# A change to a kernel

A Trainium2 kernel in Tile for eight cores. Each change is traced through the code before it is run; then its result is given, and at the end why.

## The inputs

From the reference program:

~~~python
kernel_name = 'mk_cond_resid_d2_seqx_r2_c152d2'
~~~

The reference program's inputs, by name, type and shape, before any split over the cores:

~~~text
x: bfloat16 [4, 1024, 1024]
fside_BxSx1_0: bfloat16 [4, 1024, 1]
cond_2048: bfloat16 [4, 1024]
L1_cond_W_emb: bfloat16 [1024, 2048]
L1_cond_b_emb: bfloat16 [2048]
L1_cond_g_norm: bfloat16 [1024]
L1_cond_W_qkv: bfloat16 [1024, 3072]
L1_cond_g_q: bfloat16 [64]
L1_cond_g_k: bfloat16 [64]
L1_cond_W_out: bfloat16 [1024, 1024]
~~~

## The kernel

This version passes the check below.

~~~python
import numpy as np
import concourse.bass as bass
import concourse.tile as tile
from concourse import mybir
from concourse.libnrt import (
    PhysicalAddress,
    get_dma_mask_from_physical,
    logical_to_physical_core_id,
)
from concourse.masks import make_identity
F32 = mybir.dt.float32
BF16 = mybir.dt.bfloat16
AF = mybir.ActivationFunctionType
ALU = mybir.AluOpType
AX = mybir.AxisListType
P = 128
K_TOP = 10240
SAMPLE_TARGET = 2340
GRID_S = [0.5 / 4096, 0.72 / 4096, 0.88 / 4096, 1.04 / 4096, 1.3 / 4096, 1.8 / 4096]
GRID_E = [0.84, 0.89, 0.925, 0.96, 1.0]
GRID_2 = [0.994, 0.997, 1.0, 1.003, 1.006]
GRID_3 = [0.9988, 0.9994, 1.0, 1.0006, 1.0012]
PAIR = ("core_a", "core_b")
ALL = ("core_a", "core_b", "hbm")
def input_shard_spec():
    return {
        "x": (PAIR, None, None),
        "fside_BxSx1_0": (PAIR, None, None),
        "L1_cond_W_emb": (None, ALL),
        "L1_cond_b_emb": (ALL,),
    }
def _peer(arm, rank):
    lg = arm.logical - arm.logical % 8 + rank
    phys = logical_to_physical_core_id(lg, arm.pa.node_id, trn_type="TRN2")
    pa = PhysicalAddress.from_phys(phys, arm.pa.node_id)
    return pa, get_dma_mask_from_physical(arm.pa.phys, phys)
def kernel(tc, ins, outs):
    nc = tc.nc
    from contextlib import ExitStack
    with ExitStack() as es:
        _body(es, tc, nc, ins, outs[0])
def _body(es, tc, nc, ins, out):
    x, fs, cond = ins["x"], ins["fside_BxSx1_0"], ins["cond_2048"]
    w_emb, b_emb = ins["L1_cond_W_emb"], ins["L1_cond_b_emb"]
    w_qkv, w_out = ins["L1_cond_W_qkv"], ins["L1_cond_W_out"]
    g_norm, g_q, g_k = ins["L1_cond_g_norm"], ins["L1_cond_g_q"], ins["L1_cond_g_k"]
    cst = es.enter_context(tc.sbuf_pool(name="cst", bufs=1))
    wts = es.enter_context(tc.sbuf_pool(name="wts", bufs=1))
    big = es.enter_context(tc.sbuf_pool(name="big", bufs=1))
    sm = es.enter_context(tc.sbuf_pool(name="sm", bufs=4))
    al = es.enter_context(tc.sbuf_pool(name="al", bufs=1))
    wk = es.enter_context(tc.sbuf_pool(name="wk", bufs=2))
    pmm = es.enter_context(tc.psum_pool(name="pmm", bufs=2))
    pss = es.enter_context(tc.psum_pool(name="pss", bufs=5))
    pso = es.enter_context(tc.psum_pool(name="pso", bufs=1))
    dram = es.enter_context(tc.tile_pool(name="dram", bufs=1, space=bass.MemoryType.DRAM))
    pid = nc.partition_id()
    batch = pid // 2
    half = pid % 2
    nc.scalar.preload_act_table_set("natural_log_exp_and_others")
    ident = cst.tile([P, P], BF16, name="ident")
    make_identity(nc, ident[:])
    ident_f = cst.tile([P, P], F32, name="ident_f")
    make_identity(nc, ident_f[:])
    ones_f = cst.tile([P, P], F32, name="ones_f")
    nc.gpsimd.memset(ones_f[:], 1.0)
    half_f = cst.tile([P, P], F32, name="half_f")
    nc.gpsimd.memset(half_f[:], 0.5)
    bones = cst.tile([P, P], BF16, name="bones")
    nc.gpsimd.memset(bones[:], 0.0)
    nc.gpsimd.memset(bones[0:64, 0:64], 1.0)
    nc.gpsimd.memset(bones[64:128, 64:128], 1.0)
    eps = cst.tile([P, 1], F32, name="eps")
    nc.gpsimd.memset(eps[:], 1e-6)
    neg = cst.tile([P, P], F32, name="neg")
    nc.gpsimd.memset(neg[:], -3.0e38)
    own0 = half * 512
    oth0 = 512 - half * 512
    xt = big.tile([P, 4, 1024], BF16, name="xt")
    st = cst.tile([P, 4], BF16, name="st")
    trow = cst.tile([P, 1024], BF16, name="trow")
    for r in range(4):
        nc.sync.dma_start(out=xt[:, r, :], in_=x[0, bass.ds(own0 + r * P, P), :])
        if r == 0:
            nc.scalar.dma_start(out=trow[:], in_=cond[bass.ds(batch, 1), :].to_broadcast([P, 1024]))
    nc.scalar.dma_start(out=st[:], in_=fs[0, bass.ds(own0, 512), :].rearrange("(r p) o -> p (r o)", p=P))
    wemb_t = al.tile([P, 8, 256], BF16, name="wemb_t", offset=40960)
    cond_t = cst.tile([4, 1024], BF16, name="cond_t")
    nc.scalar.dma_start(out=cond_t[:], in_=cond[:, :])
    nc.scalar.dma_start(out=wemb_t[:], in_=w_emb.rearrange("(k p) n -> p k n", p=P))
    bemb_t = cst.tile([4, 256], BF16, name="bemb_t")
    nc.scalar.dma_start(out=bemb_t[:], in_=b_emb.rearrange("(o n) -> o n", o=1).to_broadcast([4, 256]))
    eye4 = nc.inline_tensor(np.eye(4, dtype=np.float32), name="eye4")
    bsel = cst.tile([4, 1], F32, name="bsel")
    nc.scalar.dma_start(out=bsel[:], in_=eye4[bass.ds(batch, 1), :].rearrange("o b -> b o"))
    gn = cst.tile([P, 8], BF16, name="gn")
    nc.scalar.dma_start(out=gn[:], in_=g_norm.rearrange("(k p) -> p k", p=P))
    gqk = cst.tile([P, 2], BF16, name="gqk")
    for j, g in enumerate((g_q, g_k)):
        for i in range(2):
            nc.scalar.dma_start(out=gqk[64 * i : 64 * i + 64, j : j + 1], in_=g.rearrange("(p o) -> p o", o=1))
    consts = nc.inline_tensor(np.tile(np.concatenate([np.array(GRID_S + GRID_E + GRID_2 + GRID_3, dtype=np.float32), np.arange(1, 9, dtype=np.float32)]), (P, 1)), name="consts")
    gr = cst.tile([P, len(GRID_S) + len(GRID_E) + len(GRID_2) + len(GRID_3) + 8], F32, name="gr")
    nc.scalar.dma_start(out=gr[:], in_=consts[:, :])
    wqkv_t = wts.tile([P, 8, 3072], BF16, name="wqkv_t")
    wv = w_qkv.rearrange("(k p) n -> p k n", p=P)
    for part in (1, 2, 0):
        nc.sync.dma_start(out=wqkv_t[:, :, part * 1024 : part * 1024 + 1024], in_=wv[:, :, part * 1024 : part * 1024 + 1024])
    wout_t = wts.tile([P, 8, 1024], BF16, name="wout_t")
    nc.sync.dma_start(out=wout_t[:], in_=w_out.rearrange("(k p) n -> p k n", p=P))
    gg = cst.tile([P, 1], F32, name="gg")
    nc.vector.tensor_scalar(gg[:], gqk[:, 0:1], gqk[:, 1:2], None, ALU.mult)
    nc.vector.tensor_scalar(gg[:], gg[:], 0.125, None, ALU.mult)
    ss_mine = cst.tile([4, 256], F32, name="ss_mine")
    ss_all = cst.tile([4, 8, 256], F32, name="ss_all")
    samp = cst.tile([P, 2, 128], F32, name="samp")
    cand = cst.tile([P, 2, 132], F32, name="cand")
    k_peer = big.tile([P, 8, 512], BF16, name="k_peer")
    v_own = big.tile([P, 4, 16, 65], BF16, name="v_own")
    v_peer = big.tile([P, 4, 16, 65], BF16, name="v_peer")
    recv = dram.tile([7, 512, 1024], BF16, name="recv")
    nc.gpsimd.memset(v_own[:, :, :, 64:65], 1.0)
    cc = es.enter_context(
        tc.collective(
            replica_groups=[list(range(8))],
            shared_outs=[ss_all[:], samp[:, 1, :], cand[:, 1, :], k_peer[:], v_peer[:], recv[:]],
            sems=6,
        )
    )
    s_ss, s_k, s_v, s_o, s_smp, s_cand = cc.sems
    def swap(dst, src, sem):
        for arm in tc.SwitchCoreId([mybir.EngineType.Pool], n=128):
            pa, mask = _peer(arm, (arm.logical % 8) ^ 1)
            cc.remote_dma(dst, src, remote_sem=sem, pid=pa.pnc, routing_id=pa.rid, dma_engine_mask=mask)
            cc.wait_inc(sem, mask.bit_count(), acquire=[dst])
    v = al.tile([P, 4, 1024], F32, name="v", offset=0)
    exs = [al.tile([P, 1024], F32, name=f"ex{i}", offset=16384 + 4096 * i) for i in range(2)]
    sqs = [al.tile([P, 1024], BF16, name=f"sq{i}", offset=40960 + 2048 * i) for i in range(2)]
    ws = [al.tile([P, 1024], F32, name=f"w{i}", offset=24576 + 4096 * i) for i in range(3)]
    junk_a = al.tile([P, 1024], BF16, name="junk_a", offset=36864)
    junk_v = al.tile([P, 256], F32, name="junk_v", offset=38912)
    def gate_values(xr, sr, vr, base, ex):
        m1 = wk.tile([P, 512], BF16, name="m1", bufs=1)
        nc.vector.tensor_max(m1[:], xr[:, 0:512], xr[:, 512:1024])
        m2 = wk.tile([P, 256], BF16, name="m2", bufs=1)
        nc.vector.tensor_max(m2[:], m1[:, 0:256], m1[:, 256:512])
        m3 = wk.tile([P, 128], BF16, name="m3", bufs=1)
        nc.vector.tensor_max(m3[:], m2[:, 0:128], m2[:, 128:256])
        nmx = sm.tile([P, 1], F32, name="nmx")
        nc.vector.tensor_reduce(nmx[:], m3[:], AX.X, ALU.max, negate=True)
        ssum = sm.tile([P, 1], F32, name="ssum")
        nc.scalar.activation(ex[:], xr, AF.Exp, bias=nmx[:], accum_out=ssum[:])
        ci = sm.tile([P, 1], F32, name="ci")
        nc.vector.reciprocal(ci[:], ssum[:])
        nc.vector.tensor_scalar(ci[:], ci[:], sr, 1.0 / 32.0, ALU.mult, ALU.mult)
        nc.vector.scalar_tensor_tensor(vr, ex[:], ci[:], trow[:], ALU.mult, ALU.mult)
        nc.vector.copy_predicated(vr[:, bass.ds(base, P)], ident_f[:].bitcast(mybir.dt.uint32), neg[:])
    for r in range(4):
        gate_values(xt[:, r, :], st[:, r : r + 1], v[:, r, :], own0 + r * P, exs[r % 2])
        for j in range(4):
            c0 = 256 * r + 64 * j
            nc.vector.max(samp[:, 0, (4 * r + j) * 8 : (4 * r + j) * 8 + 8], v[:, r, c0 : c0 + 64])
    swap(samp[:, 1, :], samp[:, 0, :], s_smp)
    def count_grid(data, tg, n, nd):
        cnt = sm.tile([P, 8], F32, name="cnt")
        ntg = sm.tile([P, 8], F32, name="ntg")
        nc.vector.tensor_scalar(ntg[:, nd:n], tg[:, nd:n], -1.0, None, ALU.mult)
        for g in range(n):
            if g < nd:
                nc.vector.tensor_scalar(junk_v[:].rearrange("p (a b) -> p a b", a=2), data, tg[:, g : g + 1], None, ALU.is_ge, ALU.add, accum_out=cnt[:, g : g + 1])
            else:
                nc.scalar.activation(junk_a[:, 0:256].rearrange("p (a b) -> p a b", a=2), data, AF.Sign, bias=ntg[:, g : g + 1], accum_out=cnt[:, g : g + 1])
        nc.vector.tensor_scalar(cnt[:, nd:n], cnt[:, nd:n], 0.5, 128.0, ALU.mult, ALU.add)
        c_ps = pmm.tile([P, 8], F32, tag="mm", name="c_ps")
        nc.tensor.matmul(c_ps[:, 0:n], lhsT=ones_f[:], rhs=cnt[:, 0:n], start=True, stop=True)
        return c_ps
    def interp(tg, c_ps, n, target, sub):
        num = sm.tile([P, 8], F32, name="num")
        nc.vector.tensor_scalar(num[:, 0:n], c_ps[:, 0:n], target, sub, ALU.subtract, ALU.add)
        den = sm.tile([P, 8], F32, name="den")
        nc.vector.tensor_sub(den[:, 0 : n - 1], num[:, 0 : n - 1], num[:, 1:n])
        nc.vector.tensor_scalar(den[:, 0 : n - 1], den[:, 0 : n - 1], 1.0, None, ALU.max)
        nc.vector.reciprocal(den[:, 0 : n - 1], den[:, 0 : n - 1])
        nc.vector.tensor_mul(num[:, 0 : n - 1], num[:, 0 : n - 1], den[:, 0 : n - 1])
        nc.vector.tensor_scalar(num[:, 0 : n - 1], num[:, 0 : n - 1], 0.0, 1.0, ALU.max, ALU.min)
        dt_ = sm.tile([P, 8], F32, name="dt_")
        nc.vector.tensor_sub(dt_[:, 0 : n - 1], tg[:, 1:n], tg[:, 0 : n - 1])
        acc = sm.tile([P, 1], F32, name="acc")
        nc.vector.scalar_tensor_tensor(den[:, 0 : n - 1], num[:, 0 : n - 1], 1.0, dt_[:, 0 : n - 1], ALU.mult, ALU.mult, accum_out=acc[:])
        t = sm.tile([P, 1], F32, name="t")
        nc.vector.tensor_add(t[:], acc[:], tg[:, 0:1])
        return t
    def grid(base, off, n):
        tg = sm.tile([P, 8], F32, name="tg")
        nc.vector.tensor_scalar(tg[:, 0:n], gr[:, off : off + n], base[:], None, ALU.mult)
        return tg
    et_ps = pmm.tile([P, 8, 4], BF16, tag="mm", name="et_ps")
    for k in range(8):
        nc.tensor.transpose(et_ps[:, k, :], cond_t[:, k * P : k * P + P], ident[0:4, 0:4])
    embT = cst.tile([P, 8, 4], BF16, name="embT")
    nc.vector.tensor_copy(embT[:], et_ps[:])
    ss_ps = pmm.tile([4, 256], F32, tag="mm", name="ss_ps")
    for k in range(8):
        nc.tensor.matmul(ss_ps[:], lhsT=embT[:, k, :], rhs=wemb_t[:, k, :], start=k == 0, stop=k == 7)
    nc.vector.tensor_add(ss_mine[:], ss_ps[:], bemb_t[:])
    inc = cc.remote_dma_broadcast_einops(ss_all[:], ss_mine[:], remote_sem=s_ss, repeat="R p f -> S p R f")
    cc.wait_inc(s_ss, inc, acquire=[ss_all[:]])
    sst_ps = pmm.tile([P, 16], F32, tag="mm", name="sst_ps")
    for j in range(16):
        nc.tensor.matmul(sst_ps[:, j : j + 1], lhsT=ss_all[:, j // 2, (j % 2) * P : (j % 2) * P + P], rhs=bsel[:], start=True, stop=True)
    a_t = cst.tile([P, 8], F32, name="a_t")
    b_t = cst.tile([P, 8], F32, name="b_t")
    nc.vector.scalar_tensor_tensor(a_t[:], sst_ps[:, 0:8], 1.0, gn[:], ALU.add, ALU.mult)
    nc.vector.tensor_copy(b_t[:], sst_ps[:, 8:16])
    sv = samp[:].rearrange("p a (s e) -> p a s e", e=8)
    sg = sm.tile([P, 1], F32, name="sg")
    nc.vector.tensor_reduce(sg[:], sv[:, :, :, 0], AX.XY, ALU.add)
    t0_ps = pmm.tile([P, 1], F32, tag="mm", name="t0_ps")
    nc.tensor.matmul(t0_ps[:], lhsT=ones_f[:], rhs=sg[:], start=True, stop=True)
    n = len(GRID_S)
    tg = grid(t0_ps, 0, n)
    t_hi = interp(tg, count_grid(samp[:], tg, n, 4), n, float(SAMPLE_TARGET), 0.0)
    nt_hi = sm.tile([P, 1], F32, name="nt_hi")
    nc.vector.tensor_scalar(nt_hi[:], t_hi[:], -1.0, None, ALU.mult)
    for i, r in enumerate((3, 0, 1, 2)):
        w = ws[i % 3]
        if r == 3:
            w = ws[2]
            nc.gpsimd.tensor_scalar(w[:], v[:, r, :], t_hi[:], None, ALU.is_lt)
            nc.gpsimd.tensor_mul(w[:], w[:], v[:, r, :])
        else:
            w = ws[r % 2]
            nc.vector.scalar_tensor_tensor(w[:], v[:, r, :], t_hi[:], v[:, r, :], ALU.is_lt, ALU.mult)
        nc.scalar.activation(junk_a[:], v[:, r, :], AF.Sign, bias=nt_hi[:], accum_out=cand[:, 0, 128 + r : 129 + r])
        if r != 3:
            for j in range(4):
                nc.vector.max(cand[:, 0, (4 * r + j) * 8 : (4 * r + j) * 8 + 8], w[:, 256 * j : 256 * j + 256])
    for j in range(4):
        nc.vector.max(cand[:, 0, (12 + j) * 8 : (12 + j) * 8 + 8], ws[2][:, 256 * j : 256 * j + 256])
    swap(cand[:, 1, :], cand[:, 0, :], s_cand)
    sg2 = sm.tile([P, 1], F32, name="sg2")
    nc.vector.tensor_reduce(sg2[:], cand[:, :, 128:132], AX.XY, ALU.add)
    m_ps = pmm.tile([P, 1], F32, tag="mm", name="m_ps")
    nc.tensor.matmul(m_ps[:], lhsT=half_f[:], rhs=sg2[:], start=True, stop=True)
    rank = sm.tile([P, 1], F32, name="rank")
    nc.vector.tensor_scalar(rank[:], m_ps[:], -1.0, float(K_TOP - 524288), ALU.mult, ALU.add)
    E = cand[:, :, 0:128]
    off = len(GRID_S)
    t_e = t_hi
    for gi, gd in enumerate((GRID_E, GRID_2, GRID_3)):
        n = len(gd)
        tg = grid(t_e, off, n)
        off += n
        t_e = interp(tg, count_grid(E, tg, n, 3), n, rank[:], 4.5 if gi == 2 else 0.0)
    c2 = sm.tile([P, 1], F32, name="c2")
    w2 = wk.tile([P, 2, 128], F32, name="w2", bufs=1)
    nc.vector.tensor_scalar(w2[:], E, t_e[:], None, ALU.is_ge, ALU.add, accum_out=c2[:])
    c2_ps = pmm.tile([P, 1], F32, tag="mm", name="c2_ps")
    nc.tensor.matmul(c2_ps[:], lhsT=ones_f[:], rhs=c2[:], start=True, stop=True)
    nc.vector.scalar_tensor_tensor(w2[:], E, t_e[:], E, ALU.is_lt, ALU.mult)
    top = sm.tile([P, 8], F32, name="top")
    nc.vector.max(top[:], w2[:].rearrange("p a b -> p (a b)"))
    f_ps = pss.tile([P, 3, P], F32, tag="s", name="f_ps")
    for j in range(3):
        nc.tensor.matmul(f_ps[:, j, :], lhsT=top[:, j : j + 1].to_broadcast([P, P]), rhs=ident_f[:], start=True, stop=True)
    srt = sm.tile([P, 8], F32, name="srt")
    nc.vector.max(srt[:], f_ps[:].rearrange("p a b -> p (a b)"))
    mm = sm.tile([P, 1], F32, name="mm")
    nc.vector.tensor_sub(mm[:], rank[:], c2_ps[:])
    sel = sm.tile([P, 8], F32, name="sel")
    thr = cst.tile([P, 1], F32, name="thr")
    nc.vector.scalar_tensor_tensor(sel[:], gr[:, off : off + 8], mm[:], srt[:], ALU.is_equal, ALU.mult, accum_out=thr[:])
    chk = sm.tile([P, 2], F32, name="chk")
    nc.vector.tensor_scalar(w2[:], E, thr[:], None, ALU.is_ge, ALU.add, accum_out=chk[:, 0:1])
    j16 = sm.tile([P, 2, 16], F32, name="j16")
    cv = E.rearrange("p a (s e) -> p a s e", e=8)
    nc.vector.tensor_scalar(j16[:], cv[:, :, :, 7], thr[:], None, ALU.is_ge, ALU.add, accum_out=chk[:, 1:2])
    k_ps = pmm.tile([P, 2], F32, tag="mm", name="k_ps")
    nc.tensor.matmul(k_ps[:], lhsT=ones_f[:], rhs=chk[:], start=True, stop=True)
    bad = sm.tile([P, 3], F32, name="bad")
    nc.vector.tensor_scalar(bad[:, 0:1], k_ps[:, 0:1], rank[:], None, ALU.not_equal)
    nc.vector.tensor_scalar(bad[:, 1:2], thr[:], 0.0, None, ALU.is_le)
    nc.vector.tensor_copy(bad[:, 2:3], k_ps[:, 1:2])
    badi = cst.tile([P, 1], mybir.dt.int32, name="badi")
    bads = sm.tile([P, 1], F32, name="bads")
    nc.vector.tensor_reduce(bads[:], bad[:], AX.X, ALU.add)
    nc.vector.tensor_copy(badi[:], bads[:])
    xp = big.tile([P, 4, 1024], F32, name="xp")
    xn = big.tile([P, 4, 1024], BF16, name="xn")
    xnT = al.tile([P, 8, 512], BF16, name="xnT", offset=16384)
    k_own = al.tile([P, 8, 512], BF16, name="k_own", offset=0)
    qT = al.tile([P, 8, 512], BF16, name="qT", offset=8192)
    def norm_rows():
        for r in range(4):
            nc.vector.scalar_tensor_tensor(xp[:, r, :], v[:, r, :], thr[:], xt[:, r, :], ALU.is_ge, ALU.add)
            sq = sqs[r % 2]
            ms = sm.tile([P, 1], F32, name="ms")
            nc.scalar.activation(sq[:], xp[:, r, :], AF.Square, accum_out=ms[:])
            rs = sm.tile([P, 1], F32, name="rs")
            nc.scalar.activation(rs[:], ms[:], AF.Ln, bias=eps[:], scale=1.0 / 1024)
            nc.scalar.activation(rs[:], rs[:], AF.Exp, scale=-0.5)
            nc.vector.tensor_scalar(xn[:, r, :], xp[:, r, :], rs[:], None, ALU.mult)
    norm_rows()
    flag = nc.values_load(badi[0:1, 0:1], min_val=0, max_val=1 << 24)
    with tc.If(flag != 0):
        vp = al.tile([P, 4, 1024], F32, name="vp", offset=24576)
        sp_ = sm.tile([P, 4], BF16, name="sp_")
        nc.sync.dma_start(out=sp_[:], in_=fs[0, bass.ds(oth0, 512), :].rearrange("(r p) o -> p (r o)", p=P))
        for r in range(4):
            xq = sqs[0]
            nc.sync.dma_start(out=xq[:], in_=x[0, bass.ds(oth0 + r * P, P), :])
            gate_values(xq[:], sp_[:, r : r + 1], vp[:, r, :], oth0 + r * P, exs[0])
        mx = sm.tile([P, 2], F32, name="mx")
        nc.vector.tensor_reduce(mx[:, 0:1], trow[:], AX.X, ALU.max, apply_absolute_value=True)
        sa = sm.tile([P, 8], F32, name="sa")
        nc.vector.tensor_copy(sa[:, 0:4], st[:])
        nc.vector.tensor_copy(sa[:, 4:8], sp_[:])
        nc.vector.tensor_reduce(mx[:, 1:2], sa[:], AX.X, ALU.max, apply_absolute_value=True)
        b_ps = pmm.tile([P, 1], F32, tag="mm", name="b_ps")
        nc.tensor.matmul(b_ps[:], lhsT=ones_f[:], rhs=mx[:, 1:2], start=True, stop=True)
        hi = cst.tile([P, 1], F32, name="hi")
        nc.vector.tensor_scalar(hi[:], b_ps[:], mx[:, 0:1], None, ALU.mult)
        nc.vector.tensor_scalar(thr[:], hi[:], -1.0, None, ALU.mult)
        with tc.For_i(0, 52, 1):
            mid = sm.tile([P, 1], F32, name="mid")
            nc.vector.tensor_scalar(mid[:], thr[:], hi[:], 0.5, ALU.add, ALU.mult)
            bcn = sm.tile([P, 2], F32, name="bcn")
            for j, src in enumerate((v, vp)):
                nc.vector.tensor_scalar(xn[:], src[:], mid[:], None, ALU.is_ge, ALU.add, accum_out=bcn[:, j : j + 1])
            bc_ps = pmm.tile([P, 1], F32, tag="mm", name="bc_ps")
            for j in range(2):
                nc.tensor.matmul(bc_ps[:], lhsT=ones_f[:], rhs=bcn[:, j : j + 1], start=j == 0, stop=j == 1)
            ge = sm.tile([P, 2], F32, name="ge")
            nc.vector.tensor_scalar(ge[:, 0:1], bc_ps[:], float(K_TOP), None, ALU.is_ge)
            nc.vector.tensor_scalar(ge[:, 1:2], bc_ps[:], float(K_TOP), None, ALU.is_lt)
            nc.vector.copy_predicated(thr[:], ge[:, 0:1].bitcast(mybir.dt.uint32), mid[:])
            nc.vector.copy_predicated(hi[:], ge[:, 1:2].bitcast(mybir.dt.uint32), mid[:])
        norm_rows()
    for k in range(8):
        nc.gpsimd.tensor_add(wout_t[:, k, k * P : k * P + P], wout_t[:, k, k * P : k * P + P], ident[:])
    for k in range(8):
        tp = pmm.tile([P, 512], BF16, tag="mm", name="tp")
        for r in range(4):
            nc.tensor.transpose(tp[:, r * P : r * P + P], xn[:, r, k * P : k * P + P], ident[:])
        nc.vector.tensor_scalar(xnT[:, k, :], tp[:], a_t[:, k : k + 1], b_t[:, k : k + 1], ALU.mult, ALU.add)
    def qk_chunk(c, which, dst, g):
        ps = pss.tile([P, 512], F32, tag="s", name="ps")
        col = which * 1024 + c * P
        for k in range(8):
            nc.tensor.matmul(ps[:], lhsT=wqkv_t[:, k, col : col + P], rhs=xnT[:, k, :], start=k == 0, stop=k == 7)
        s2 = wk.tile([P, 512], BF16, name="s2")
        nc.scalar.activation(s2[:], ps[:], AF.Square)
        ps2 = pmm.tile([P, 512], F32, tag="mm", name="ps2")
        nc.tensor.matmul(ps2[:], lhsT=bones[:], rhs=s2[:], start=True, stop=True)
        rr = wk.tile([P, 512], F32, name="rr")
        nc.scalar.activation(rr[:], ps2[:], AF.Ln, bias=eps[:], scale=1.0 / 64)
        nc.scalar.activation(rr[:], rr[:], AF.Exp, scale=-0.5)
        if g is None:
            nc.vector.tensor_mul(dst[:, c, :], ps[:], rr[:])
        else:
            nc.vector.scalar_tensor_tensor(dst[:, c, :], ps[:], g[:], rr[:], ALU.mult, ALU.mult)
    for c in range(8):
        qk_chunk(c, 1, k_own, None)
    for r in range(4):
        for n in range(2):
            ps = pss.tile([P, 512], F32, tag="s", name="ps")
            for k in range(8):
                nc.tensor.matmul(ps[:], lhsT=xnT[:, k, r * P : r * P + P], rhs=wqkv_t[:, k, 2048 + n * 512 : 2560 + n * 512], start=k == 0, stop=k == 7)
            nc.vector.tensor_copy(v_own[:, r, 8 * n : 8 * n + 8, 0:64], ps[:].rearrange("p (h d) -> p h d", d=64))
    swap(k_peer[:], k_own[:], s_k)
    swap(v_peer[:], v_own[:], s_v)
    for c in range(8):
        qk_chunk(c, 0, qT, gg)
    QC = 256
    ptt = [[al.tile([P, 8, QC], BF16, name=f"pt{j}{i}", offset=24576 + 4096 * (2 * j + i)) for i in range(2)] for j in range(2)]
    NQ = QC // P
    fin = xn
    for qc in range(512 // QC):
        q0 = qc * QC
        o_n = wk.tile([P, NQ, 1024], BF16, name="o_n")
        for c in range(8):
            pts = ptt[c % 2]
            for g in range(4):
                kt0 = 2 * g
                src = k_own if kt0 < 4 else k_peer
                sps = []
                for i in range(2):
                    sp_i = pss.tile([P, 2, QC], F32, tag="s", name=f"sp{i}")
                    sps.append(sp_i)
                for j in range(2):
                    kk = (kt0 + j) % 4
                    for i in range(2):
                        hs = slice(64 * i, 64 * i + 64)
                        nc.tensor.matmul(sps[i][:, j, :], lhsT=src[hs, c, kk * P : kk * P + P], rhs=qT[hs, c, q0 : q0 + QC], start=True, stop=True)
                for i in range(2):
                    nc.scalar.activation(pts[i][:, kt0 : kt0 + 2, :], sps[i][:], AF.Exp)
            op = pso.tile([P, 2, NQ, 65], F32, name="op")
            for i in range(2):
                for q in range(NQ):
                    for kt in range(8):
                        vs = v_own if kt < 4 else v_peer
                        nc.tensor.matmul(op[:, i, q, :], lhsT=pts[i][:, kt, q * P : q * P + P], rhs=vs[:, kt % 4, 2 * c + i, :], start=kt == 0, stop=kt == 7)
            ri = sm.tile([P, 2, NQ, 1], F32, name="ri")
            nc.vector.reciprocal(ri[:], op[:, :, :, 64:65])
            for i in range(2):
                nc.vector.tensor_mul(o_n[:, :, (2 * c + i) * 64 : (2 * c + i) * 64 + 64], op[:, i, :, 0:64], ri[:, i].to_broadcast([P, NQ, 64]))
        for q in range(NQ):
            r = qc * NQ + q
            oT = wk.tile([P, 8, P], BF16, name="oT", bufs=1)
            tp = pmm.tile([P, 8, P], BF16, tag="mm", name="tp2")
            for c in range(8):
                nc.tensor.transpose(tp[:, c, :], o_n[:, q, c * P : c * P + P], ident[:])
            nc.vector.tensor_copy(oT[:], tp[:])
            for n in range(2):
                ps = pmm.tile([P, 512], F32, tag="mm", name="psf")
                for c in range(8):
                    nc.tensor.matmul(ps[:], lhsT=oT[:, c, :], rhs=wout_t[:, c, n * 512 : n * 512 + 512], start=c == 0, stop=c == 7)
                nc.vector.tensor_add(fin[:, r, n * 512 : n * 512 + 512], ps[:], xp[:, r, n * 512 : n * 512 + 512])
    outv = out.rearrange("b (h s) n -> (b h) s n", h=2)
    for r in range(4):
        nc.sync.dma_start(out=outv[0, r * P : r * P + P, :], in_=fin[:, r, :])
    for arm in tc.SwitchCoreId([mybir.EngineType.Pool, mybir.EngineType.SP], n=128):
        me = arm.logical % 8
        if me != 0:
            pa, mask = _peer(arm, 0)
            for r in range(4):
                cc.remote_dma(recv[me - 1, r * P : r * P + P, :], fin[:, r, :], remote_sem=s_o, pid=pa.pnc, routing_id=pa.rid, dma_engine_mask=mask)
        else:
            tot = sum(4 * get_dma_mask_from_physical(_peer(arm, q)[0].phys, arm.pa.phys).bit_count() for q in range(1, 8))
            cc.wait_inc(s_o, tot, acquire=[recv[:]])
            for q in range(1, 8):
                nc.sync.dma_start(out=outv[q, :, :], in_=recv[q - 1, :, :])
~~~

## The check

Each version is built for the chip and then run in the instruction-level simulator with its race detector on. The run must end, and the outputs must be finite and agree with the reference within bounds. A version can fail by a data race, a semaphore race, a deadlock, NaN or inf, wrong values, a read of memory that it has not written, or a refusal by the build. The simulator fills memory that was never written with NaN and refuses most reads of bytes that still belong to an earlier tile. Tile gives a tile its slot at its first write; tiles of one tag take their slots in the order in which the code first writes them, while other ready work may be reordered; a deadlock over slots is found when the kernel is built. The race detector takes semaphore waits and drains, with what follows from them, as order. Queue order serves between TensorE's matmuls and transposes, except in the row-tile case below; on another engine it does not order a compute instruction's write after an earlier compute instruction's read, whatever the distance. It also counts as data races, when nothing orders them, two engines on one PSUM bank and 32-partition quadrant, reads included; two matmuls from different row tiles of one tiling mode into one bank and quadrant; and two Pool instructions in which different Q7 cores both read or both write the same 16 partitions, the cores being counted from each operand's start partition. A wait on an engine's compute instruction covers its earlier compute instructions. Most reads of SBUF or PSUM bytes last written under another tensor's name are refused, padding included.

## Change 1, to the kernel above

~~~diff
--- before.py
+++ after.py
@@ -16,10 +16,10 @@
 P = 128
 K_TOP = 10240
 SAMPLE_TARGET = 2340
-GRID_S = [0.5 / 4096, 0.72 / 4096, 0.88 / 4096, 1.04 / 4096, 1.3 / 4096, 1.8 / 4096]
-GRID_E = [0.84, 0.89, 0.925, 0.96, 1.0]
-GRID_2 = [0.994, 0.997, 1.0, 1.003, 1.006]
-GRID_3 = [0.9988, 0.9994, 1.0, 1.0006, 1.0012]
+GRID_S = [r / 4096 for r in (0.5, 0.75, 0.92, 1.06, 1.2, 1.7)]
+GRID_E = [0.82, 0.89, 0.92, 0.945, 0.97, 1.0]
+GRID_2 = [1.0 - 0.00045 * j for j in range(15, -1, -1)]
+WINDOW = 60.0
 PAIR = ("core_a", "core_b")
 ALL = ("core_a", "core_b", "hbm")
 def input_shard_spec():
@@ -64,8 +64,10 @@
     make_identity(nc, ident_f[:])
     ones_f = cst.tile([P, P], F32, name="ones_f")
     nc.gpsimd.memset(ones_f[:], 1.0)
-    half_f = cst.tile([P, P], F32, name="half_f")
-    nc.gpsimd.memset(half_f[:], 0.5)
+    nhalf_f = cst.tile([P, P], F32, name="nhalf_f")
+    nc.gpsimd.memset(nhalf_f[:], -0.5)
+    c128 = cst.tile([P, 4], F32, name="c128")
+    nc.gpsimd.memset(c128[:], 128.0)
     bones = cst.tile([P, P], BF16, name="bones")
     nc.gpsimd.memset(bones[:], 0.0)
     nc.gpsimd.memset(bones[0:64, 0:64], 1.0)
@@ -79,40 +81,40 @@
     xt = big.tile([P, 4, 1024], BF16, name="xt")
     st = cst.tile([P, 4], BF16, name="st")
     trow = cst.tile([P, 1024], BF16, name="trow")
-    for r in range(4):
+    nc.sync.dma_start(out=xt[:, 0, :], in_=x[0, bass.ds(own0, P), :])
+    nc.scalar.dma_start(out=st[:], in_=fs[0, bass.ds(own0, 512), :].rearrange("(r p) o -> p (r o)", p=P))
+    for r in range(1, 4):
         nc.sync.dma_start(out=xt[:, r, :], in_=x[0, bass.ds(own0 + r * P, P), :])
-        if r == 0:
-            nc.scalar.dma_start(out=trow[:], in_=cond[bass.ds(batch, 1), :].to_broadcast([P, 1024]))
-    nc.scalar.dma_start(out=st[:], in_=fs[0, bass.ds(own0, 512), :].rearrange("(r p) o -> p (r o)", p=P))
+    nc.scalar.dma_start(out=trow[:], in_=cond[bass.ds(batch, 1), :].to_broadcast([P, 1024]))
+    n_gr = len(GRID_S) + len(GRID_E) + len(GRID_2) + 8
+    consts = nc.inline_tensor(np.tile(np.concatenate([np.array(GRID_S + GRID_E + GRID_2, dtype=np.float32), np.arange(1, 9, dtype=np.float32)]), (P, 1)), name="consts")
+    gr = cst.tile([P, n_gr], F32, name="gr")
+    nc.sync.dma_start(out=gr[:], in_=consts[:, :])
     wemb_t = al.tile([P, 8, 256], BF16, name="wemb_t", offset=40960)
     cond_t = cst.tile([4, 1024], BF16, name="cond_t")
-    nc.scalar.dma_start(out=cond_t[:], in_=cond[:, :])
-    nc.scalar.dma_start(out=wemb_t[:], in_=w_emb.rearrange("(k p) n -> p k n", p=P))
-    bemb_t = cst.tile([4, 256], BF16, name="bemb_t")
-    nc.scalar.dma_start(out=bemb_t[:], in_=b_emb.rearrange("(o n) -> o n", o=1).to_broadcast([4, 256]))
+    nc.sync.dma_start(out=cond_t[:], in_=cond[:, :])
+    bemb_t = cst.tile([P, 2], BF16, name="bemb_t")
+    nc.sync.dma_start(out=bemb_t[:], in_=b_emb.rearrange("(j p) -> p j", p=P))
+    nc.sync.dma_start(out=wemb_t[:], in_=w_emb.rearrange("(k p) n -> p k n", p=P))
+    wqkv_t = wts.tile([P, 8, 3072], BF16, name="wqkv_t")
+    wv = w_qkv.rearrange("(k p) n -> p k n", p=P)
+    wout_t = wts.tile([P, 8, 1024], BF16, name="wout_t")
+    def load_qkv(part, after=None):
+        if after is not None:
+            nc.gpsimd.tensor_copy(wqkv_t[0:1, 0, part * 1024 : part * 1024 + 1], after)
+        nc.sync.dma_start(out=wqkv_t[:, :, part * 1024 : part * 1024 + 1024], in_=wv[:, :, part * 1024 : part * 1024 + 1024])
+    load_qkv(1)
     eye4 = nc.inline_tensor(np.eye(4, dtype=np.float32), name="eye4")
-    bsel = cst.tile([4, 1], F32, name="bsel")
-    nc.scalar.dma_start(out=bsel[:], in_=eye4[bass.ds(batch, 1), :].rearrange("o b -> b o"))
+    bsel = cst.tile([P, 4], F32, name="bsel")
+    nc.sync.dma_start(out=bsel[:], in_=eye4[bass.ds(batch, 1), :].to_broadcast([P, 4]))
     gn = cst.tile([P, 8], BF16, name="gn")
-    nc.scalar.dma_start(out=gn[:], in_=g_norm.rearrange("(k p) -> p k", p=P))
+    nc.sync.dma_start(out=gn[:], in_=g_norm.rearrange("(k p) -> p k", p=P))
     gqk = cst.tile([P, 2], BF16, name="gqk")
     for j, g in enumerate((g_q, g_k)):
         for i in range(2):
-            nc.scalar.dma_start(out=gqk[64 * i : 64 * i + 64, j : j + 1], in_=g.rearrange("(p o) -> p o", o=1))
-    consts = nc.inline_tensor(np.tile(np.concatenate([np.array(GRID_S + GRID_E + GRID_2 + GRID_3, dtype=np.float32), np.arange(1, 9, dtype=np.float32)]), (P, 1)), name="consts")
-    gr = cst.tile([P, len(GRID_S) + len(GRID_E) + len(GRID_2) + len(GRID_3) + 8], F32, name="gr")
-    nc.scalar.dma_start(out=gr[:], in_=consts[:, :])
-    wqkv_t = wts.tile([P, 8, 3072], BF16, name="wqkv_t")
-    wv = w_qkv.rearrange("(k p) n -> p k n", p=P)
-    for part in (1, 2, 0):
-        nc.sync.dma_start(out=wqkv_t[:, :, part * 1024 : part * 1024 + 1024], in_=wv[:, :, part * 1024 : part * 1024 + 1024])
-    wout_t = wts.tile([P, 8, 1024], BF16, name="wout_t")
-    nc.sync.dma_start(out=wout_t[:], in_=w_out.rearrange("(k p) n -> p k n", p=P))
-    gg = cst.tile([P, 1], F32, name="gg")
-    nc.vector.tensor_scalar(gg[:], gqk[:, 0:1], gqk[:, 1:2], None, ALU.mult)
-    nc.vector.tensor_scalar(gg[:], gg[:], 0.125, None, ALU.mult)
-    ss_mine = cst.tile([4, 256], F32, name="ss_mine")
-    ss_all = cst.tile([4, 8, 256], F32, name="ss_all")
+            nc.sync.dma_start(out=gqk[64 * i : 64 * i + 64, j : j + 1], in_=g.rearrange("(p o) -> p o", o=1))
+    ss_mine = cst.tile([P, 8], F32, name="ss_mine")
+    ss_all = cst.tile([P, 8, 8], F32, name="ss_all")
     samp = cst.tile([P, 2, 128], F32, name="samp")
     cand = cst.tile([P, 2, 132], F32, name="cand")
     k_peer = big.tile([P, 8, 512], BF16, name="k_peer")
@@ -136,18 +138,18 @@
     v = al.tile([P, 4, 1024], F32, name="v", offset=0)
     exs = [al.tile([P, 1024], F32, name=f"ex{i}", offset=16384 + 4096 * i) for i in range(2)]
     sqs = [al.tile([P, 1024], BF16, name=f"sq{i}", offset=40960 + 2048 * i) for i in range(2)]
-    ws = [al.tile([P, 1024], F32, name=f"w{i}", offset=24576 + 4096 * i) for i in range(3)]
+    ws = [al.tile([P, 1024], F32, name=f"w{i}", offset=24576 + 4096 * i) for i in range(2)]
+    ws += [al.tile([P, 1024], F32, name=f"w{i}", offset=16384 + 4096 * (i - 2)) for i in (2, 3)]
     junk_a = al.tile([P, 1024], BF16, name="junk_a", offset=36864)
     junk_v = al.tile([P, 256], F32, name="junk_v", offset=38912)
-    def gate_values(xr, sr, vr, base, ex):
-        m1 = wk.tile([P, 512], BF16, name="m1", bufs=1)
-        nc.vector.tensor_max(m1[:], xr[:, 0:512], xr[:, 512:1024])
-        m2 = wk.tile([P, 256], BF16, name="m2", bufs=1)
-        nc.vector.tensor_max(m2[:], m1[:, 0:256], m1[:, 256:512])
-        m3 = wk.tile([P, 128], BF16, name="m3", bufs=1)
-        nc.vector.tensor_max(m3[:], m2[:, 0:128], m2[:, 128:256])
+    def gate_values(xr, sr, vr, base, ex, pool_max=False):
+        eng = nc.gpsimd if pool_max else nc.vector
+        m1 = wk.tile([P, 512], BF16, name="m1")
+        eng.tensor_max(m1[:], xr[:, 0:512], xr[:, 512:1024])
+        m2 = wk.tile([P, 256], BF16, name="m2")
+        eng.tensor_max(m2[:], m1[:, 0:256], m1[:, 256:512])
         nmx = sm.tile([P, 1], F32, name="nmx")
-        nc.vector.tensor_reduce(nmx[:], m3[:], AX.X, ALU.max, negate=True)
+        nc.vector.tensor_reduce(nmx[:], m2[:], AX.X, ALU.max, negate=True)
         ssum = sm.tile([P, 1], F32, name="ssum")
         nc.scalar.activation(ex[:], xr, AF.Exp, bias=nmx[:], accum_out=ssum[:])
         ci = sm.tile([P, 1], F32, name="ci")
@@ -161,115 +163,116 @@
             c0 = 256 * r + 64 * j
             nc.vector.max(samp[:, 0, (4 * r + j) * 8 : (4 * r + j) * 8 + 8], v[:, r, c0 : c0 + 64])
     swap(samp[:, 1, :], samp[:, 0, :], s_smp)
-    def count_grid(data, tg, n, nd):
-        cnt = sm.tile([P, 8], F32, name="cnt")
-        ntg = sm.tile([P, 8], F32, name="ntg")
-        nc.vector.tensor_scalar(ntg[:, nd:n], tg[:, nd:n], -1.0, None, ALU.mult)
-        for g in range(n):
-            if g < nd:
-                nc.vector.tensor_scalar(junk_v[:].rearrange("p (a b) -> p a b", a=2), data, tg[:, g : g + 1], None, ALU.is_ge, ALU.add, accum_out=cnt[:, g : g + 1])
-            else:
-                nc.scalar.activation(junk_a[:, 0:256].rearrange("p (a b) -> p a b", a=2), data, AF.Sign, bias=ntg[:, g : g + 1], accum_out=cnt[:, g : g + 1])
-        nc.vector.tensor_scalar(cnt[:, nd:n], cnt[:, nd:n], 0.5, 128.0, ALU.mult, ALU.add)
-        c_ps = pmm.tile([P, 8], F32, tag="mm", name="c_ps")
-        nc.tensor.matmul(c_ps[:, 0:n], lhsT=ones_f[:], rhs=cnt[:, 0:n], start=True, stop=True)
-        return c_ps
-    def interp(tg, c_ps, n, target, sub):
-        num = sm.tile([P, 8], F32, name="num")
-        nc.vector.tensor_scalar(num[:, 0:n], c_ps[:, 0:n], target, sub, ALU.subtract, ALU.add)
-        den = sm.tile([P, 8], F32, name="den")
-        nc.vector.tensor_sub(den[:, 0 : n - 1], num[:, 0 : n - 1], num[:, 1:n])
-        nc.vector.tensor_scalar(den[:, 0 : n - 1], den[:, 0 : n - 1], 1.0, None, ALU.max)
-        nc.vector.reciprocal(den[:, 0 : n - 1], den[:, 0 : n - 1])
-        nc.vector.tensor_mul(num[:, 0 : n - 1], num[:, 0 : n - 1], den[:, 0 : n - 1])
-        nc.vector.tensor_scalar(num[:, 0 : n - 1], num[:, 0 : n - 1], 0.0, 1.0, ALU.max, ALU.min)
-        dt_ = sm.tile([P, 8], F32, name="dt_")
-        nc.vector.tensor_sub(dt_[:, 0 : n - 1], tg[:, 1:n], tg[:, 0 : n - 1])
-        acc = sm.tile([P, 1], F32, name="acc")
-        nc.vector.scalar_tensor_tensor(den[:, 0 : n - 1], num[:, 0 : n - 1], 1.0, dt_[:, 0 : n - 1], ALU.mult, ALU.mult, accum_out=acc[:])
-        t = sm.tile([P, 1], F32, name="t")
-        nc.vector.tensor_add(t[:], acc[:], tg[:, 0:1])
-        return t
-    def grid(base, off, n):
-        tg = sm.tile([P, 8], F32, name="tg")
-        nc.vector.tensor_scalar(tg[:, 0:n], gr[:, off : off + n], base[:], None, ALU.mult)
-        return tg
     et_ps = pmm.tile([P, 8, 4], BF16, tag="mm", name="et_ps")
     for k in range(8):
         nc.tensor.transpose(et_ps[:, k, :], cond_t[:, k * P : k * P + P], ident[0:4, 0:4])
     embT = cst.tile([P, 8, 4], BF16, name="embT")
     nc.vector.tensor_copy(embT[:], et_ps[:])
-    ss_ps = pmm.tile([4, 256], F32, tag="mm", name="ss_ps")
-    for k in range(8):
-        nc.tensor.matmul(ss_ps[:], lhsT=embT[:, k, :], rhs=wemb_t[:, k, :], start=k == 0, stop=k == 7)
-    nc.vector.tensor_add(ss_mine[:], ss_ps[:], bemb_t[:])
+    ss_ps = pmm.tile([P, 2, 4], F32, tag="mm", name="ss_ps")
+    for j in range(2):
+        for k in range(8):
+            nc.tensor.matmul(ss_ps[:, j, :], lhsT=wemb_t[:, k, j * P : j * P + P], rhs=embT[:, k, :], start=k == 0, stop=k == 7)
+    for j in range(2):
+        nc.vector.tensor_scalar(ss_mine[:, 4 * j : 4 * j + 4], ss_ps[:, j, :], bemb_t[:, j : j + 1], None, ALU.add)
     inc = cc.remote_dma_broadcast_einops(ss_all[:], ss_mine[:], remote_sem=s_ss, repeat="R p f -> S p R f")
-    cc.wait_inc(s_ss, inc, acquire=[ss_all[:]])
-    sst_ps = pmm.tile([P, 16], F32, tag="mm", name="sst_ps")
-    for j in range(16):
-        nc.tensor.matmul(sst_ps[:, j : j + 1], lhsT=ss_all[:, j // 2, (j % 2) * P : (j % 2) * P + P], rhs=bsel[:], start=True, stop=True)
-    a_t = cst.tile([P, 8], F32, name="a_t")
-    b_t = cst.tile([P, 8], F32, name="b_t")
-    nc.vector.scalar_tensor_tensor(a_t[:], sst_ps[:, 0:8], 1.0, gn[:], ALU.add, ALU.mult)
-    nc.vector.tensor_copy(b_t[:], sst_ps[:, 8:16])
+    def count_grid(data, tg, n, nd):
+        cnt = sm.tile([P, 8], F32, name="cnt")
+        for g in range(n):
+            if g < nd:
+                nc.vector.tensor_scalar(junk_v[:].rearrange("p (a b) -> p a b", a=2), data, tg[:, g : g + 1], None, ALU.is_ge, ALU.add, accum_out=cnt[:, g : g + 1])
+            else:
+                nc.scalar.activation(junk_a[:, 0:256].rearrange("p (a b) -> p a b", a=2), data, AF.Sign, bias=tg[:, g : g + 1], scale=-1.0, accum_out=cnt[:, g : g + 1])
+        c_ps = pmm.tile([P, 8], F32, tag="mm", name="c_ps")
+        nc.tensor.matmul(c_ps[:, 0:nd], lhsT=ones_f[:], rhs=cnt[:, 0:nd], start=True, stop=True)
+        nc.tensor.matmul(c_ps[:, nd:n], lhsT=ones_f[:], rhs=c128[:, 0 : n - nd], start=True, stop=False)
+        nc.tensor.matmul(c_ps[:, nd:n], lhsT=nhalf_f[:], rhs=cnt[:, nd:n], start=False, stop=True)
+        return c_ps
+    def interp(tg, off, c_ps, n, target, sub, nxt, n2):
+        tgn0 = sm.tile([P, 16], F32, name="tgn0")
+        nc.gpsimd.tensor_scalar(tgn0[:, 0:n2], gr[:, nxt : nxt + n2], tg[:, 0:1], None, ALU.mult)
+        dt_ = sm.tile([P, 16], F32, name="dt_")
+        nc.gpsimd.tensor_sub(dt_[:, 0 : n - 1], tg[:, 1:n], tg[:, 0 : n - 1])
+        num = sm.tile([P, 16], F32, name="num")
+        nc.vector.tensor_scalar(num[:, 0:n], c_ps[:, 0:n], target, sub, ALU.subtract, ALU.add)
+        den = sm.tile([P, 16], F32, name="den")
+        nc.vector.scalar_tensor_tensor(den[:, 0 : n - 1], num[:, 0 : n - 1], 0.25, num[:, 1:n], ALU.add, ALU.subtract)
+        nc.vector.reciprocal(den[:, 0 : n - 1], den[:, 0 : n - 1])
+        nc.vector.scalar_tensor_tensor(num[:, 0 : n - 1], num[:, 0 : n - 1], 0.0, den[:, 0 : n - 1], ALU.max, ALU.mult)
+        acc = sm.tile([P, 1], F32, name="acc")
+        nc.vector.scalar_tensor_tensor(den[:, 0 : n - 1], num[:, 0 : n - 1], 1.0, dt_[:, 0 : n - 1], ALU.min, ALU.mult, accum_out=acc[:])
+        tgn = sm.tile([P, 16], F32, name="tgn")
+        nc.vector.scalar_tensor_tensor(tgn[:, 0:n2], gr[:, nxt : nxt + n2], acc[:], tgn0[:, 0:n2], ALU.mult, ALU.add)
+        return tgn
+    n_s, n_e, n_2 = len(GRID_S), len(GRID_E), len(GRID_2)
+    one_c = n_s + n_e + n_2
     sv = samp[:].rearrange("p a (s e) -> p a s e", e=8)
     sg = sm.tile([P, 1], F32, name="sg")
     nc.vector.tensor_reduce(sg[:], sv[:, :, :, 0], AX.XY, ALU.add)
     t0_ps = pmm.tile([P, 1], F32, tag="mm", name="t0_ps")
     nc.tensor.matmul(t0_ps[:], lhsT=ones_f[:], rhs=sg[:], start=True, stop=True)
-    n = len(GRID_S)
-    tg = grid(t0_ps, 0, n)
-    t_hi = interp(tg, count_grid(samp[:], tg, n, 4), n, float(SAMPLE_TARGET), 0.0)
-    nt_hi = sm.tile([P, 1], F32, name="nt_hi")
-    nc.vector.tensor_scalar(nt_hi[:], t_hi[:], -1.0, None, ALU.mult)
-    for i, r in enumerate((3, 0, 1, 2)):
-        w = ws[i % 3]
-        if r == 3:
-            w = ws[2]
-            nc.gpsimd.tensor_scalar(w[:], v[:, r, :], t_hi[:], None, ALU.is_lt)
-            nc.gpsimd.tensor_mul(w[:], w[:], v[:, r, :])
-        else:
-            w = ws[r % 2]
-            nc.vector.scalar_tensor_tensor(w[:], v[:, r, :], t_hi[:], v[:, r, :], ALU.is_lt, ALU.mult)
-        nc.scalar.activation(junk_a[:], v[:, r, :], AF.Sign, bias=nt_hi[:], accum_out=cand[:, 0, 128 + r : 129 + r])
-        if r != 3:
-            for j in range(4):
-                nc.vector.max(cand[:, 0, (4 * r + j) * 8 : (4 * r + j) * 8 + 8], w[:, 256 * j : 256 * j + 256])
-    for j in range(4):
-        nc.vector.max(cand[:, 0, (12 + j) * 8 : (12 + j) * 8 + 8], ws[2][:, 256 * j : 256 * j + 256])
+    tgs = sm.tile([P, 8], F32, name="tgs")
+    nc.vector.tensor_scalar(tgs[:, 0:n_s], gr[:, 0:n_s], t0_ps[:], None, ALU.mult)
+    load_qkv(2, samp[0:1, 1, 0:1])
+    tge = interp(tgs, 0, count_grid(samp[:], tgs, n_s, 3), n_s, float(SAMPLE_TARGET), 0.0, n_s, n_e)
+    t_hi = tge[:, n_e - 1 : n_e]
+    for r in (3, 2):
+        nc.gpsimd.tensor_scalar(ws[r][:], v[:, r, :], t_hi, None, ALU.is_lt)
+        nc.gpsimd.tensor_mul(ws[r][:], ws[r][:], v[:, r, :])
+    for r in (0, 1, 3, 2):
+        if r < 2:
+            nc.vector.scalar_tensor_tensor(ws[r][:], v[:, r, :], t_hi, v[:, r, :], ALU.is_lt, ALU.mult)
+        nc.scalar.activation(junk_a[:], v[:, r, :], AF.Sign, bias=t_hi, scale=-1.0, accum_out=cand[:, 0, 128 + r : 129 + r])
+        for j in range(4):
+            nc.vector.max(cand[:, 0, (4 * r + j) * 8 : (4 * r + j) * 8 + 8], ws[r][:, 256 * j : 256 * j + 256])
     swap(cand[:, 1, :], cand[:, 0, :], s_cand)
     sg2 = sm.tile([P, 1], F32, name="sg2")
     nc.vector.tensor_reduce(sg2[:], cand[:, :, 128:132], AX.XY, ALU.add)
     m_ps = pmm.tile([P, 1], F32, tag="mm", name="m_ps")
-    nc.tensor.matmul(m_ps[:], lhsT=half_f[:], rhs=sg2[:], start=True, stop=True)
+    nc.tensor.matmul(m_ps[:], lhsT=nhalf_f[:], rhs=sg2[:], start=True, stop=True)
     rank = sm.tile([P, 1], F32, name="rank")
     nc.vector.tensor_scalar(rank[:], m_ps[:], -1.0, float(K_TOP - 524288), ALU.mult, ALU.add)
     E = cand[:, :, 0:128]
-    off = len(GRID_S)
-    t_e = t_hi
-    for gi, gd in enumerate((GRID_E, GRID_2, GRID_3)):
-        n = len(gd)
-        tg = grid(t_e, off, n)
-        off += n
-        t_e = interp(tg, count_grid(E, tg, n, 3), n, rank[:], 4.5 if gi == 2 else 0.0)
+    load_qkv(0, cand[0:1, 1, 0:1])
+    nc.sync.dma_start(out=wout_t[:], in_=w_out.rearrange("(k p) n -> p k n", p=P))
+    tg2 = interp(tge, n_s, count_grid(E, tge, n_e, 3), n_e, rank[:], float(WINDOW), n_s + n_e, n_2)
+    t_w = tg2[:, n_2 - 1 : n_2]
+    w2 = wk.tile([P, 2, 128], F32, name="w2")
+    nc.vector.scalar_tensor_tensor(w2[:], E, t_w, E, ALU.is_lt, ALU.mult)
+    few = sm.tile([P, 8], F32, name="few")
+    nc.vector.max(few[:], w2[:].rearrange("p a b -> p (a b)"))
+    cw = sm.tile([P, 1], F32, name="cw")
+    nc.vector.tensor_scalar(w2[:], E, t_w, None, ALU.is_ge, ALU.add, accum_out=cw[:])
+    cw_ps = pmm.tile([P, 1], F32, tag="mm", name="cw_ps")
+    nc.tensor.matmul(cw_ps[:], lhsT=ones_f[:], rhs=cw[:], start=True, stop=True)
+    rank2 = sm.tile([P, 1], F32, name="rank2")
+    nc.vector.tensor_sub(rank2[:], rank[:], cw_ps[:])
+    ge2 = sm.tile([P, n_2, 8], F32, name="ge2")
+    nc.vector.tensor_tensor(ge2[:], few[:].unsqueeze(1).to_broadcast([P, n_2, 8]), tg2[:, 0:n_2].unsqueeze(2).to_broadcast([P, n_2, 8]), ALU.is_ge)
+    cg2 = sm.tile([P, n_2], F32, name="cg2")
+    nc.vector.tensor_reduce(cg2[:], ge2[:], AX.X, ALU.add)
+    c2g_ps = pmm.tile([P, 16], F32, tag="mm", name="c2g_ps")
+    nc.tensor.matmul(c2g_ps[:, 0:n_2], lhsT=ones_f[:], rhs=cg2[:], start=True, stop=True)
+    tg3 = interp(tg2, 0, c2g_ps, n_2, rank2[:], 4.5, one_c, 1)
+    t_e = tg3[:, 0:1]
+    few2 = sm.tile([P, 8], F32, name="few2")
     c2 = sm.tile([P, 1], F32, name="c2")
-    w2 = wk.tile([P, 2, 128], F32, name="w2", bufs=1)
-    nc.vector.tensor_scalar(w2[:], E, t_e[:], None, ALU.is_ge, ALU.add, accum_out=c2[:])
+    nc.vector.tensor_scalar(few2[:], few[:], t_e, None, ALU.is_ge, ALU.add, accum_out=c2[:])
     c2_ps = pmm.tile([P, 1], F32, tag="mm", name="c2_ps")
     nc.tensor.matmul(c2_ps[:], lhsT=ones_f[:], rhs=c2[:], start=True, stop=True)
-    nc.vector.scalar_tensor_tensor(w2[:], E, t_e[:], E, ALU.is_lt, ALU.mult)
+    few3 = sm.tile([P, 8], F32, name="few3")
+    nc.vector.scalar_tensor_tensor(few3[:], few[:], t_e, few[:], ALU.is_lt, ALU.mult)
     top = sm.tile([P, 8], F32, name="top")
-    nc.vector.max(top[:], w2[:].rearrange("p a b -> p (a b)"))
+    nc.vector.max(top[:], few3[:])
     f_ps = pss.tile([P, 3, P], F32, tag="s", name="f_ps")
     for j in range(3):
         nc.tensor.matmul(f_ps[:, j, :], lhsT=top[:, j : j + 1].to_broadcast([P, P]), rhs=ident_f[:], start=True, stop=True)
     srt = sm.tile([P, 8], F32, name="srt")
     nc.vector.max(srt[:], f_ps[:].rearrange("p a b -> p (a b)"))
     mm = sm.tile([P, 1], F32, name="mm")
-    nc.vector.tensor_sub(mm[:], rank[:], c2_ps[:])
+    nc.vector.tensor_sub(mm[:], rank2[:], c2_ps[:])
     sel = sm.tile([P, 8], F32, name="sel")
     thr = cst.tile([P, 1], F32, name="thr")
-    nc.vector.scalar_tensor_tensor(sel[:], gr[:, off : off + 8], mm[:], srt[:], ALU.is_equal, ALU.mult, accum_out=thr[:])
+    nc.vector.scalar_tensor_tensor(sel[:], gr[:, one_c : one_c + 8], mm[:], srt[:], ALU.is_equal, ALU.mult, accum_out=thr[:])
     chk = sm.tile([P, 2], F32, name="chk")
     nc.vector.tensor_scalar(w2[:], E, thr[:], None, ALU.is_ge, ALU.add, accum_out=chk[:, 0:1])
     j16 = sm.tile([P, 2, 16], F32, name="j16")
@@ -338,6 +341,18 @@
         norm_rows()
     for k in range(8):
         nc.gpsimd.tensor_add(wout_t[:, k, k * P : k * P + P], wout_t[:, k, k * P : k * P + P], ident[:])
+    cc.wait_inc(s_ss, inc, acquire=[ss_all[:]])
+    sst = cst.tile([P, 16, 4], F32, name="sst")
+    nc.vector.tensor_mul(sst[:], ss_all[:].rearrange("p r (j b) -> p (r j) b", b=4), bsel[:].unsqueeze(1).to_broadcast([P, 16, 4]))
+    sst_r = cst.tile([P, 16], F32, name="sst_r")
+    nc.vector.tensor_reduce(sst_r[:], sst[:], AX.X, ALU.add)
+    a_t = cst.tile([P, 8], F32, name="a_t")
+    b_t = cst.tile([P, 8], F32, name="b_t")
+    nc.vector.scalar_tensor_tensor(a_t[:], sst_r[:, 0:8], 1.0, gn[:], ALU.add, ALU.mult)
+    nc.vector.tensor_copy(b_t[:], sst_r[:, 8:16])
+    gg = cst.tile([P, 1], F32, name="gg")
+    nc.vector.tensor_scalar(gg[:], gqk[:, 0:1], gqk[:, 1:2], None, ALU.mult)
+    nc.vector.tensor_scalar(gg[:], gg[:], 0.125, None, ALU.mult)
     for k in range(8):
         tp = pmm.tile([P, 512], BF16, tag="mm", name="tp")
         for r in range(4):
~~~

### Trace

1. The hunks in order.
 - Constants: `GRID_S` 6 values, `GRID_E` 6, `GRID_2` 16, `GRID_3` gone, `WINDOW` 60.
 - `half_f` becomes `nhalf_f` (-0.5), and `c128` is new.
 - Loads move to `nc.sync`. `bemb_t` becomes [P,2] and `bsel` [P,4]. `load_qkv` adds a one-element Pool copy into `wqkv_t` before its DMA. `ss_mine` is [P,8] and `ss_all` [P,8,8].
 - Pool `al`: `ws` goes from three tiles at 24576, 28672, 32768 to four at 24576, 28672, 16384, 20480.
 - `gate_values`: `m1` and `m2` take two buffers and `m3` goes.
 - The embedding matmul is transposed. `count_grid` and `interp` are rewritten, and the selection uses `few`, `ge2`, `tg2`, `tg3`.
 - The `s_ss` wait, `a_t`, `b_t` and `gg` move after the `tc.If`.

2. Embedding. For j=0..1, `ss_ps[:, j, :]` takes `wemb_t[:, k, j*P:...]` (K=128, M=128) against `embT[:, k, :]` (N=4). The group j=0 ends before j=1 starts, so the bit clear of the second start touches only a finished group and no data. The bias is a [P,1] bf16 scalar, which the Trainium skill allows VectorE to read at its own dtype. Column 256R + 128j + p lands at `ss_all[p, R, 4j+b]`. The view `p r (j b) -> p (r j) b` puts it at index 2R+j, which for k=0..7 is feature 128k+p and for 8..15 the shift. `bsel` is the one-hot batch row on every partition. The values are right.

3. Does the late `cc.wait_inc(s_ss, inc, acquire=[ss_all[:]])` leave a read uncovered? The first reader of `ss_all` is `nc.vector.tensor_mul(sst[:], ...)`, directly after it. `s_ss` is its own semaphore, apart from `s_smp` and `s_cand`. The sends precede the waits on all cores. Closed.

4. `load_qkv(2, samp[0:1, 1, 0:1])`: Pool writes one bf16 element, then the DMA overwrites it. This is a write after write on the same tile, which Tile orders with a semaphore. `samp[:, 1]` is acquired by `swap` before. Part 0 does the same with `cand`. No Pool operand touches PSUM: `interp` gives Pool `gr`, `tg` and SBUF outputs only.

5. `count_grid` arithmetic. For a Sign column, ScalarE sums sign(tg - x) over 256 elements per partition. `c128` under `ones_f` gives 128*128 = 16384, half of 32768, and `nhalf_f` adds -0.5 times the sum: the count of elements at or above tg. In the PSUM bank, columns 0:nd finish first, then `start=True` on nd:n, then `start=False` adds to those columns, whose bits were just set. With nd=3 and n=6, `c128[:, 0:3]` fits in 4 columns. Closed.

6. `rank`. The sum of sign(t_hi - v) over both halves under -0.5 gives the same m as before, so rank = 10240 - (524288 + m). Correct.

7. `interp`. t = tg[0] + acc, and `tgn = gr*acc + gr*tg0` equals the grid at t. `den` is num[g] + 0.25 - num[g+1], at least 0.25 for non-increasing counts, so no division by zero. `n_2`=16 fits the [P,16] tiles. `one_c`=28, with `gr` 36 wide, holds 1.0, and 28:36 holds 1..8. `t_w` aims at rank-60, above the answer; `few` keeps eight per partition below it; `rank2 = rank - cw`. A poor guess makes `bad` nonzero through `k_ps` against `rank`, and the exact bisection takes over. Values hold.

8. Slots of `sm` and `pmm`. `tgn` is written three times with four buffers. `ge2` has one writer. Each `mm` PSUM tile from `t0_ps` to `k_ps` is read before the second next one needs its slot. No cycle here.

9. Space. `ss_all` falls from 8192 to 256 bytes per partition and `ss_mine` from 1024 to 32. `wk` grows by 1024+512-256+1024 = 2304, and `sm` by about 3.5 KiB. The net is a reduction.

10. Pool `al`, byte ranges. `exs[0]` is 16384..20479 and `exs[1]` 20480..24575. New `ws[2]` is 16384..20479 and `ws[3]` 20480..24575. `wemb_t` at 40960..45055 meets only `sqs`, first written in `norm_rows`, after the embedding matmuls.

11. Lifetimes. `exs[1]` is used at r=1 and r=3 of the first gate loop only, so `ws[3]` may follow it. `exs[0]` is used at r=0 and r=2, but also inside the conditional: `gate_values(xq[:], sp_[:, r : r + 1], vp[:, r, :], oth0 + r * P, exs[0])`, four times. That is traced after `nc.gpsimd.tensor_scalar(ws[2][:], v[:, 2, :], t_hi, ...)`.

12. Does the old code have a tile written inside the lifetime of another at the same bytes? `ws` occupied 24576..36863, clear of `exs`. `vp` at 24576..40959 is first written after the last use of `ws`, `junk_a` and `junk_v`. `xnT` at 16384 follows the If, `k_own` and `qT` follow `v`, and `ptt` follows `vp`. Every overlap was end-to-start; `ws[2]` inside `exs[0]` is the first that is not.

13. The cycle. A tile's release depends on all its accessors, so `exs[0]` releases only after the If block. `ws[2]` takes its bytes at its first write and so needs that release. The If needs `flag`, loaded from `badi`, which comes from `bad`, `k_ps`, `chk`, `E`, that is from `cand`, whose columns for r=2 come from `nc.vector.max(..., ws[2][:, 256*j : ...])`. So `ws[2]` waits for the If, and the If waits for `ws[2]`. A branch not taken at run time does not help, because its instructions are accessors at build time.

14. Could the overlap be harmless? If explicit offsets were tracked by address alone, the block rewrites `exs[0]` by `nc.scalar.activation(ex[:], ...)` before reading it, and `ws[2]` is dead by then, so data would be right. The printed lines do not show how `offset=` is enforced; the rule of release by all accessors points to the cycle.

15. Weighing. Arithmetic, semaphores, banks and space close. The one fault is `ws[2]` laid over `exs[0]`, still to be used in the fallback, and it is met while the schedule is built, on every schedule. The forecast is a slot deadlock found by the build; the doubt is whether offset tiles are tracked by address only.

Verdict before the run: it deadlocks (chance of passing: 35 in 100).

### Result

The version deadlocked.

~~~text
concourse.bass_interp.DeadlockException: Deadlock detected!
Tile w2_203 (needed by I-598, InstTensorScalarPtr from kernel.py::219) is waiting for a slot of tag 'offset=16384 bytes=4096 bufs=1 align_bytes=32' of pool 'al' (bufs=1); all of that tag's slots are held by ex0_197.
If the tiles on a line above must be live at the same time, raise bufs= for their tag or give some of them another tag.
If tiles on the same bytes must be live at the same time, give one of them other bytes, for example with offset= or a larger ring window.
Core 0, ins I-599, InstTensorTensor from kernel.py::220 deadlocked waiting for instruction I-598, InstTensorScalarPtr from kernel.py::219 to complete in instruction I-599
Core 0, ins I-618, InstMax from kernel.py::226 deadlocked waiting for instruction I-599, InstTensorTensor from kernel.py::220 to complete in instruction I-618
Core 0, ins I-619, InstMax from kernel.py::226 deadlocked waiting for instruction I-599, InstTensorTensor from kernel.py::220 to complete in instruction I-619
Core 0, ins I-622, BassTileSwitchBlock from kernel.py::134 deadlocked waiting for instruction I-619, InstMax from kernel.py::226 to complete in instruction I-622
Core 0, ins I-622, BassTileSwitchBlock from kernel.py::134 deadlocked waiting for instruction I-621, InstMax from kernel.py::226 to complete in instruction I-622
Core 0, ins I-880, InstTensorReduce from kernel.py::229 deadlocked waiting for instruction I-74
~~~

## Trying a fix

Step 13 found it. The message confirms it: w2_203, offset=16384, needed by I-598, waits for the slot held by ex0_197. I-599, I-618, I-619 and I-622 wait behind it. The fallback needs a separate tile on these bytes, first written after the last use of ws[2].

~~~diff
--- before.py
+++ after.py
@@ -308,4 +308,5 @@
     with tc.If(flag != 0):
         vp = al.tile([P, 4, 1024], F32, name="vp", offset=24576)
+        exq = al.tile([P, 1024], F32, name="exq", offset=16384)
         sp_ = sm.tile([P, 4], BF16, name="sp_")
         nc.sync.dma_start(out=sp_[:], in_=fs[0, bass.ds(oth0, 512), :].rearrange("(r p) o -> p (r o)", p=P))
@@ -313,5 +314,5 @@
             xq = sqs[0]
             nc.sync.dma_start(out=xq[:], in_=x[0, bass.ds(oth0 + r * P, P), :])
-            gate_values(xq[:], sp_[:, r : r + 1], vp[:, r, :], oth0 + r * P, exs[0])
+            gate_values(xq[:], sp_[:, r : r + 1], vp[:, r, :], oth0 + r * P, exq[:])
         mx = sm.tile([P, 2], F32, name="mx")
         nc.vector.tensor_reduce(mx[:, 0:1], trow[:], AX.X, ALU.max, apply_absolute_value=True)
~~~

With exs[0] last used in the first gate loop, bytes 16384 to 20479 pass end to start through ex0, w2, exq and xnT, so the cycle is gone. The new tile lies beside v and vp and adds no space. The remaining risk is a fault that the build stopped short of: the late s_ss wait, the Pool copies ahead of the weight loads, or the new selection arithmetic. The trace's checks of these make a pass more likely than not. Chance of passing: 76 in 100.

The patched version passed the check.

The run confirms that the cycle is gone and that nothing it hid fails the check; the patched version was not run on a chip. It does not show whether the fallback ran with `exq`. The patch cures the fault for the check and keeps all four `ws` tiles and the single `ex` buffer of the fallback. Bytes 32768 to 36863, which the change leaves unused until `vp` is first written, could instead hold `ws[2]`; no run tested that.

## Why change 1 failed

Tiles placed by offset that overlap keep their first writes in program order, and each waits for the last use of the tiles written earlier on its bytes. Uses inside a `tc.If` count, whether or not the branch is taken. Tile applies this rule and the build's message bears it out. Before the change the three `ws` tiles at 24576, 28672 and 32768 lay clear of `exs`, so the late use in the fallback held up none of them.

On a chip. The build stops while the instructions are being ordered, so no program exists and nothing reaches a chip.

The trace in hindsight. Step 13 decided it, and it holds. Steps 10 and 12 hold too: `ws[2]` covers 16384 to 20479, exactly `ex0`, and every earlier overlap was end-to-start. Step 14 left open whether tiles given by `offset=` are tracked by address alone; the message settles it, since the slot tag carries the offset and the slot is held by the older tile. Step 11's reading that `exs[1]` ends with the first gate loop is borne out: the patched version leaves `ws[3]` on those bytes and passes.

To carry over. When a change lays a tile on another tile's `offset=` bytes, list every accessor of the older tile, those in a later `tc.If` too, and check that none of them depends on the new tile.
